# Same-engine ordering waits on the Vector queue in a hand-synchronised attention plus gated-FFN kernel with aliased SBUF regions

A Trainium2 kernel in raw Bass for eight cores, reviewed for correctness before it was run.

## The reference

~~~python
import numpy as np
import jax
import jax.numpy as jnp
def _softmax(x, axis=-1):
    return jax.nn.softmax(x, axis=axis)
def _gelu(x):
    return jax.nn.gelu(x, approximate=True)
def _silu(x):
    return jax.nn.silu(x)
def _sigmoid(x):
    return jax.nn.sigmoid(x)
def _layernorm(x, axis=-1, eps=1e-5):
    m = jnp.mean(x, axis=axis, keepdims=True)
    v = jnp.var(x, axis=axis, keepdims=True)
    return (x - m) / jnp.sqrt(v + eps)
def _scatter_add(tgt, idx, src, axis=0):
    return tgt.at[idx].add(src)
def _segment_sum(src, seg, n):
    return jax.ops.segment_sum(src, seg, n)
kernel_name = 'mk_sandwich_d1_jaxref_2048_1ad3da'
def setup_inputs(seed: int = 0):
    np.random.seed(seed)
    _w = jnp.asarray
    def _L0_attn_setup():
        import jax, jax.numpy as jnp
        import numpy as np
        HIDDEN_DIM = 2048
        NUM_HEADS = 16
        HEAD_DIM = HIDDEN_DIM // NUM_HEADS
        key = jax.random.key(seed)
        ks = jax.random.split(key, 5)
        B, S, D = (1, 2048, HIDDEN_DIM)
        scale = 1.0 / np.sqrt(D)
        return {'x': jax.random.normal(ks[0], (B, S, D), dtype=jnp.float32), 'w_q': jax.random.normal(ks[1], (D, D), dtype=jnp.float32) * scale, 'w_k': jax.random.normal(ks[2], (D, D), dtype=jnp.float32) * scale, 'w_v': jax.random.normal(ks[3], (D, D), dtype=jnp.float32) * scale, 'w_o': jax.random.normal(ks[4], (D, D), dtype=jnp.float32) * scale}
    _L0_attn_in = _L0_attn_setup()
    def _L0_ffn_setup():
        import jax, jax.numpy as jnp
        import numpy as np
        DIM_IN = 2048
        DIM_HIDDEN = 8192
        key = jax.random.key(seed)
        k_x, k_g, k_u, k_d = jax.random.split(key, 4)
        s_in = 1.0 / np.sqrt(DIM_IN)
        s_hid = 1.0 / np.sqrt(DIM_HIDDEN)
        x = jax.random.normal(k_x, (4, 2048, DIM_IN), dtype=jnp.float32)
        w_gate = jax.random.uniform(k_g, (DIM_HIDDEN, DIM_IN), jnp.float32, -s_in, s_in)
        w_up = jax.random.uniform(k_u, (DIM_HIDDEN, DIM_IN), jnp.float32, -s_in, s_in)
        w_down = jax.random.uniform(k_d, (DIM_IN, DIM_HIDDEN), jnp.float32, -s_hid, s_hid)
        return {'x': x, 'w_gate': w_gate, 'w_up': w_up, 'w_down': w_down}
    _L0_ffn_in = _L0_ffn_setup()
    _d = {
        "L0_attn_x": _L0_attn_in["x"],
        "L0_attn_w_q": _L0_attn_in["w_q"],
        "L0_attn_w_k": _L0_attn_in["w_k"],
        "L0_attn_w_v": _L0_attn_in["w_v"],
        "L0_attn_w_o": _L0_attn_in["w_o"],
        "L0_ffn_w_gate": _L0_ffn_in["w_gate"],
        "L0_ffn_w_up": _L0_ffn_in["w_up"],
        "L0_ffn_w_down": _L0_ffn_in["w_down"],
    }
    _x0 = _d["L0_attn_x"]
    _d["L0_attn_x"] = jax.random.normal(jax.random.fold_in(jax.random.key(seed), 1), (4, 2048, 2048), dtype=_x0.dtype)
    del _x0
    return _d
def reference(L0_attn_x, L0_attn_w_q, L0_attn_w_k, L0_attn_w_v, L0_attn_w_o, L0_ffn_w_gate, L0_ffn_w_up, L0_ffn_w_down):
    def _L0_attn_ref(x, w_q, w_k, w_v, w_o):
        import jax, jax.numpy as jnp
        import numpy as np
        HIDDEN_DIM = 2048
        NUM_HEADS = 16
        HEAD_DIM = HIDDEN_DIM // NUM_HEADS
        B, S, D = x.shape
        H, Hd = (NUM_HEADS, HEAD_DIM)
        q = (x @ w_q.T).reshape(B, S, H, Hd)
        k = (x @ w_k.T).reshape(B, S, H, Hd)
        v = (x @ w_v.T).reshape(B, S, H, Hd)
        scale = 1.0 / np.sqrt(Hd).astype(np.float32)
        scores = jnp.einsum('bqhd,bkhd->bhqk', q, k) * scale
        p = jax.nn.softmax(scores, axis=-1)
        o = jnp.einsum('bhqk,bkhd->bqhd', p, v).reshape(B, S, D)
        return o @ w_o.T
    def _L0_ffn_ref(x, w_gate, w_up, w_down):
        import jax, jax.numpy as jnp
        import numpy as np
        DIM_IN = 2048
        DIM_HIDDEN = 8192
        gate = jnp.einsum('bsd,hd->bsh', x, w_gate)
        up = jnp.einsum('bsd,hd->bsh', x, w_up)
        gated = jax.nn.silu(gate) * up
        return jnp.einsum('bsh,dh->bsd', gated, w_down)
    x = L0_attn_x
    x = x + _layernorm(_L0_attn_ref(_layernorm(x, axis=-1), L0_attn_w_q, L0_attn_w_k, L0_attn_w_v, L0_attn_w_o), axis=-1)
    x = x + _layernorm(_L0_ffn_ref(_layernorm(x, axis=-1), L0_ffn_w_gate, L0_ffn_w_up, L0_ffn_w_down), axis=-1)
    return x
~~~

## The kernel before

This version failed with a data race:

~~~text
RaceCondition: Single-core race (core 0)
WRITE(ta) without proper synchronization with prior op READ(ta) which is DVE instruction #118, but this WRITE is only synchronized with DVE instructions through #117.
Prior Instruction I-12065 : DVE TensorTensor out=[dt.bfloat16@tc0_set:[[1024, 128], [1, 1024]]] in=[dt.bfloat16@ta_set:[[1024, 128], [1, 1024]], dt.bfloat16@tb_set:[[1024, 128], [1, 1024]]] op=AluOpType.add  update:S[vT]++1
Current Instruction I-12067 : DVE TensorTensor out=[dt.bfloat16@ta_set:[[1024, 128], [1, 1024]]] in=[dt.bfloat16@pt_set+4096:[[5120, 128], [1, 1024]], dt.bfloat16@pt_set:[[5120, 128], [1, 1024]]] op=AluOpType.add  update:S[vT]++1
~~~

~~~python
import contextlib
import numpy as np
import concourse.bass as bass
import concourse.mybir as mybir
from concourse.bass_utils import run_bass_kernel_spmd
F32 = mybir.dt.float32
BF16 = mybir.dt.bfloat16
U8 = mybir.dt.uint8
AF = mybir.ActivationFunctionType
ALU = mybir.AluOpType
D = 2048
S = 2048
NQ = 1024
H = 16
NKC = 16
NTC = 16
NQC = 8
NHC = 64
EPS = 1e-5
QK = float(np.float32(1.0) / np.float32(np.sqrt(128.0)))
SH = 3.0
LN1T_O = 0
VT_O = 65536
OT_O = 131072
W_O = 163840
R_O = W_O + 12288
C_O = R_O + 34816
class Ctr:
    __slots__ = ("s", "n")
    def __init__(self, s):
        self.s = s
        self.n = 0
class Buf:
    __slots__ = ("h", "wid")
    def __init__(self, h, wid):
        self.h = h
        self.wid = wid
    def __call__(self, off, *dims):
        return bass.AP(self.h, off, [[self.wid, 128]] + [list(d) for d in dims])
    def r(self, off, n):
        return bass.AP(self.h, off, [[self.wid, 128], [1, n]])
def build_nc():
    nc = bass.Bass("TRN2", target_bir_lowering=False)
    xb = nc.dram_tensor("xb", [S, D], F32, kind="ExternalInput").ap()
    wq = nc.dram_tensor("wq", [H, 128, D], F32, kind="ExternalInput").ap()
    wk = nc.dram_tensor("wk", [H, 128, D], F32, kind="ExternalInput").ap()
    wv = nc.dram_tensor("wv", [4, 4, 128, D], F32, kind="ExternalInput").ap()
    wo = nc.dram_tensor("wo", [NKC, 128, D], F32, kind="ExternalInput").ap()
    wg = nc.dram_tensor("wg", [NHC, 128, D], F32, kind="ExternalInput").ap()
    wu = nc.dram_tensor("wu", [NHC, 128, D], F32, kind="ExternalInput").ap()
    wd = nc.dram_tensor("wd", [4, 16, 128, D], F32, kind="ExternalInput").ap()
    idn = nc.dram_tensor("idn", [128, 128], F32, kind="ExternalInput").ap()
    x2s = nc.dram_tensor("x2s", [NQ, D], F32).ap()
    out = nc.dram_tensor("out", [NQ, D], F32, kind="ExternalOutput").ap()
    es = contextlib.ExitStack()
    def at(name, off, wid, dt):
        with contextlib.ExitStack() as st:
            if off:
                st.enter_context(nc.sbuf_tensor("pad_" + name, [128, off], U8))
            h = st.enter_context(nc.sbuf_tensor(name, [128, wid], dt))
        return Buf(h, wid)
    PS = Buf(es.enter_context(nc.psum_tensor("ps", [128, 4096], F32)), 4096)
    LN1T = at("ln1t", LN1T_O, 32768, BF16)
    VT = at("vt", VT_O, 32768, BF16)
    OT = at("ot", OT_O, 16384, BF16)
    XS = at("xs", OT_O, 6144, F32)
    XN = at("xn", OT_O + 24576, 4096, BF16)
    W = at("w", W_O, 6144, BF16)
    WV = at("wvs", R_O, 16384, BF16)
    KT = at("kt", R_O, 4096, BF16)
    QT = at("qt", R_O + 8192, 2048, BF16)
    PT = at("pt", R_O + 12288, 5120, BF16)
    TA = at("ta", R_O + 22528, 1024, BF16)
    TB = at("tb", R_O + 24576, 1024, BF16)
    RB = at("rb", R_O + 26624, 1024, BF16)
    REC = at("rec", R_O + 28672, 512, F32)
    PVC = at("pvc", R_O + 30720, 1024, F32)
    TC0 = at("tc0", OT_O + 30720, 1024, BF16)
    TC1 = at("tc1", LN1T_O + 49152, 1024, BF16)
    IDENT = at("ident", C_O, 128, BF16)
    ONES = at("ones", C_O + 256, 128, BF16)
    ST = at("st", C_O + 512, 48, F32)
    MV = at("mv", C_O + 704, 8, F32)
    SDV = at("sdv", C_O + 736, 8, F32)
    FS = at("fs", C_O + 768, 192, F32)
    KON = at("kon", C_O + 1536, 2, F32)
    WO = [at("wo0", VT_O, 8192, BF16), at("wo1", VT_O + 16384, 8192, BF16),
          at("wo2", VT_O + 32768, 8192, BF16), at("wo3", LN1T_O, 8192, BF16)]
    XR = at("xr", LN1T_O + 16384, 6144, F32)
    XN3 = at("xn3", LN1T_O + 40960, 4096, BF16)
    TT = at("tt", LN1T_O + 53248, 2048, F32)
    LN3T = at("ln3t", R_O, 16384, BF16)
    WE = [at("we%d" % i, W_O + 4096 * i, 2048, BF16) for i in range(3)]
    WE += [at("we%d" % (3 + i), OT_O + 4096 * i, 2048, BF16) for i in range(3)]
    SIL = at("sil", OT_O + 12288, 2048, F32)
    RING = at("ring", OT_O, 16384, BF16)
    GA = at("ga", VT_O, 32768, BF16)
    GB = at("gb", LN1T_O, 32768, BF16)
    FO = at("fo", R_O, 12288, BF16)
    X2 = [at("x2_0", R_O + 24576, 2048, F32), at("x2_1", W_O, 2048, F32)]
    X2 += [at("x2_%d" % (2 + i), VT_O + 8192 * i, 2048, F32) for i in range(6)]
    def G(hc, off, n):
        return GA.r(1024 * hc + off, n) if hc < 32 else GB.r(1024 * (hc - 32) + off, n)
    def C(name):
        return Ctr(es.enter_context(nc.semaphore(name)))
    ops = {"t": [], "v": [], "s": [], "g": [], "y": []}
    past = {}
    def op(e, f, ctr=None, k=1):
        if ctr is None:
            ops[e].append(f)
            return None
        ctr.n += k
        ops[e].append(lambda eng, f=f, s=ctr.s, k=k: f(eng).then_inc(s, k))
        return ctr, ctr.n
    def wt(e, *toks):
        for tok in toks:
            if tok is None:
                continue
            c, v = tok
            if past.get((e, c), 0) >= v:
                continue
            past[(e, c)] = v
            ops[e].append(lambda eng, s=c.s, v=v: eng.wait_ge(s, v))
    def dma(e, dst, src, ctr):
        return op(e, lambda eng: eng.dma_start(dst, src), ctr, 16)
    def mm(dst, lhsT, rhs, start, stop, ctr=None):
        return op("t", lambda e: e.matmul(dst, lhsT, rhs, start=start, stop=stop), ctr)
    def act(dst, src, fn, ctr, bias=0.0, scale=1.0):
        return op("s", lambda e: e.activation(dst, src, fn, bias=bias, scale=scale), ctr)
    def copy_s(dst, src, ctr):
        return op("s", lambda e: e.activation(dst, src, AF.Copy), ctr)
    def tadd(dst, a, b, ctr):
        def f(e):
            with nc.allow_low_precision("bf16 softmax denominator tree"):
                return e.tensor_tensor(dst, a, b, ALU.add)
        return op("v", f, ctr)
    dI = C("dI")
    vK = C("vK")
    k_ident = dma("g", IDENT.r(0, 128), idn[:, :], dI)
    op("v", lambda e: e.memset(ONES.r(0, 128), 1.0))
    op("v", lambda e: e.memset(KON.r(0, 1), EPS))
    k_const = op("v", lambda e: e.memset(KON.r(1, 1), -SH), vK)
    wt("s", k_const)
    EPSC = KON.r(0, 1)
    NEGSH = KON.r(1, 1)
    dX = [C("dX%d" % i) for i in range(3)]
    dWV = [[C("dWV%d%d" % (i, c)) for c in range(4)] for i in range(2)]
    dW = [C("dW%d" % i) for i in range(3)]
    vB = C("vB")
    vM = C("vM")
    sSD = C("sSD")
    vRS = C("vRS")
    vXN = C("vXN")
    tT = C("tT")
    sT = C("sT")
    tV = C("tV")
    sV = C("sV")
    tG = C("tG")
    x_in, aggr, xnorm, xt_pe, lnt = {}, {}, {}, {}, {}
    bank_free = {b: None for b in range(8)}
    def x_load(tc):
        if tc >= 3:
            wt("y", xnorm[tc - 3])
        x_in[tc] = dma("y", XS.r((tc % 3) * 2048, 2048), xb[tc * 128:(tc + 1) * 128, :], dX[tc % 3])
    def row_aggr(p):
        wt("v", (vB, vB.n))
        return op("v", lambda e: e.bn_aggr(MV.r(p * 2, 2), ST.r(p * 24, 24)), vM)
    def row_rstd(p, tok):
        wt("s", tok)
        sd = act(SDV.r(p * 2, 1), MV.r(p * 2 + 1, 1), AF.Sqrt, sSD, bias=EPSC)
        wt("v", sd)
        rs = op("v", lambda e: e.reciprocal(SDV.r(p * 2 + 1, 1), SDV.r(p * 2, 1)), vRS)
        wt("v", rs)
        return rs
    def x_stats(tc):
        p, sl = tc % 2, tc % 3
        wt("v", x_in[tc])
        for c in range(4):
            op("v", lambda e, c=c: e.bn_stats(ST.r(p * 24 + c * 6, 6), XS.r(sl * 2048 + c * 512, 512)), vB)
        aggr[tc] = row_aggr(p)
    def x_norm(tc):
        p, sl = tc % 2, tc % 3
        row_rstd(p, aggr[tc])
        if tc >= 2:
            wt("v", xt_pe[tc - 2])
        xnorm[tc] = op("v", lambda e: e.tensor_scalar(
            XN.r(p * 2048, 2048), XS.r(sl * 2048, 2048), MV.r(p * 2, 1), SDV.r(p * 2 + 1, 1),
            ALU.subtract, ALU.mult), vXN)
    def x_transpose(tc):
        if tc == 0:
            wt("t", k_ident)
        wt("t", xnorm[tc])
        for q in range(4):
            wt("t", bank_free[q])
            for i in range(4):
                kc = 4 * q + i
                tok = mm(PS.r(q * 512 + i * 128, 128), XN.r((tc % 2) * 2048 + kc * 128, 128),
                         IDENT.r(0, 128), True, True, tT if i == 3 else None)
            wt("s", tok)
            bank_free[q] = copy_s(LN1T(4 * q * 2048 + tc * 128, (2048, 4), (1, 128)),
                                  PS(q * 512, (128, 4), (1, 128)), sT)
        xt_pe[tc] = tok
        lnt[tc] = bank_free[3]
    wv_in = {}
    def wv_load(g):
        for c in range(4):
            if g >= 2:
                wt("g", v_pe[(NTC - 1, g - 2)])
            wv_in[(g, c)] = dma("g", WV.r((g % 2) * 8192 + c * 2048, 2048), wv[g, c, :, :], dWV[g % 2][c])
    v_pe = {}
    v_sb = {}
    v_n = [0]
    def v_proj(tc, g):
        b = 4 + v_n[0] % 4
        v_n[0] += 1
        wt("t", lnt[tc], bank_free[b])
        for kc in range(NKC):
            if kc % 4 == 0:
                wt("t", wv_in[(g, kc // 4)])
            tok = mm(PS.r(b * 512, 512), LN1T.r(kc * 2048 + tc * 128, 128),
                     WV.r((g % 2) * 8192 + kc * 512, 512), kc == 0, kc == NKC - 1,
                     tV if kc == NKC - 1 else None)
        v_pe[(tc, g)] = tok
        wt("s", tok)
        bank_free[b] = v_sb[g] = copy_s(VT.r(g * 8192 + tc * 512, 512), PS.r(b * 512, 512), sV)
    w_in = {}
    w_done = {}
    def w_load(m):
        wt("g", w_done.get(m - 3))
        src = wq if m % 2 == 0 else wk
        w_in[m] = dma("g", W.r((m % 3) * 2048, 2048), src[m // 2, :, :], dW[m % 3])
    for tc in range(3):
        x_load(tc)
    wv_load(0)
    wv_load(1)
    for m in range(3):
        w_load(m)
    x_stats(0)
    x_stats(1)
    x_norm(0)
    x_transpose(0)
    x_load(3)
    x_stats(2)
    x_norm(1)
    for k in range(NTC):
        if k + 4 < NTC:
            x_load(k + 4)
        if k + 3 < NTC:
            x_stats(k + 3)
        if k + 2 < NTC:
            x_norm_later = k + 2
        else:
            x_norm_later = None
        if k == 0:
            x_transpose(1)
        if x_norm_later is not None:
            x_norm(x_norm_later)
        v_proj(k, 0)
        if k + 2 < NTC:
            x_transpose(k + 2)
        if k >= 4:
            v_proj(k - 4, 1)
    wv_load(2)
    for tc in range(12, NTC):
        v_proj(tc, 1)
    wv_load(3)
    for g in (2, 3):
        for tc in range(NTC):
            v_proj(tc, g)
    sG = C("sG")
    tS = C("tS")
    sE = C("sE")
    tPV = C("tPV")
    sPV = C("sPV")
    vT = C("vT")
    vR = C("vR")
    tD = C("tD")
    vRec = C("vRec")
    vO = C("vO")
    tO = C("tO")
    dWO = [C("dWO%d" % i) for i in range(4)]
    k_sb, q_sb = {}, {}
    rot = [0]
    def next_bank():
        rot[0] += 1
        return 6 + (rot[0] - 1) % 2
    def proj_group(h, gi):
        b = next_bank()
        m = 2 * h if gi < 2 else 2 * h + 1
        t0 = 512 * gi if gi < 2 else 512 * (gi - 2)
        for kc in range(NKC):
            if kc == 0:
                wt("t", bank_free[b], w_in[m])
            last = kc == NKC - 1
            tok = mm(PS.r(b * 512, 512), W.r((m % 3) * 2048 + kc * 128, 128),
                     LN1T.r(kc * 2048 + t0, 512), kc == 0, last, tG if last else None)
            if last:
                w_done[m] = tok
                wt("s", tok)
                if gi < 2:
                    dst = QT.r((h % 2) * 1024 + t0, 512)
                else:
                    dst = KT.r((h % 2) * 2048 + t0, 512)
                bank_free[b] = copy_s(dst, PS.r(b * 512, 512), sG)
                if gi < 2:
                    q_sb[(h, gi)] = bank_free[b]
                else:
                    k_sb[(h, gi - 2)] = bank_free[b]
            yield
    exp_tok, pv_tok, tree_tok, sum_tok, pvc_tok, o_tok = {}, {}, {}, {}, {}, {}
    def scores(h, i):
        pr = i % 2
        if i == 0:
            wt("t", q_sb[(h, 0)], q_sb[(h, 1)])
            wt("t", bank_free[0], bank_free[1])
        if i == 1:
            wt("t", bank_free[2], bank_free[3])
        if i % 4 == 0:
            wt("t", k_sb[(h, i // 4)])
        n = 16 * h + i
        if n >= 2:
            wt("t", exp_tok[n - 2])
        for hf in range(2):
            tok = mm(PS.r(pr * 1024 + hf * 512, 512), KT.r((h % 2) * 2048 + i * 128, 128),
                     QT.r((h % 2) * 1024 + hf * 512, 512), True, True, tS if hf else None)
        wt("s", tok)
        if n >= 5:
            wt("s", pv_tok[n - 5], tree_tok[(n - 5) // 2])
        exp_tok[n] = act(PT.r((n % 5) * 1024, 1024), PS.r(pr * 1024, 1024), AF.Exp, sE,
                         bias=NEGSH, scale=QK)
        bank_free[2 * pr] = bank_free[2 * pr + 1] = exp_tok[n]
    def pv(h, i):
        n = 16 * h + i
        if i == 0:
            wt("t", v_sb[h // 4], bank_free[4], bank_free[5])
        wt("t", exp_tok[n])
        for hf in range(2):
            tok = mm(PS.r((4 + hf) * 512, 512), VT.r((h // 4) * 8192 + i * 512 + (h % 4) * 128, 128),
                     PT.r((n % 5) * 1024 + hf * 512, 512), i == 0, i == 15, tPV if hf else None)
        pv_tok[n] = tok
        if i == 15:
            wt("s", tok)
            if h >= 1:
                wt("s", o_tok[(h - 1, 1)])
            pvc_tok[h] = copy_s(PVC.r(0, 1024), PS.r(2048, 1024), sPV)
            bank_free[4] = bank_free[5] = pvc_tok[h]
    def tree(h, i):
        n = 16 * h + i
        r = i // 4
        dst = TA if i % 4 == 1 else TB
        wt("v", exp_tok[n])
        tree_tok[n // 2] = tadd(dst.r(0, 1024), PT.r(((n - 1) % 5) * 1024, 1024),
                                PT.r((n % 5) * 1024, 1024), vT)
        if i % 4 != 3:
            return
        tc = TC0 if h < H - 1 else TC1
        if r == 0 and h == H - 1:
            wt("v", w_done[2 * H - 1])
        wt("v", tree_tok[n // 2])
        part = tadd((tc if r == 0 else TA).r(0, 1024), TA.r(0, 1024), TB.r(0, 1024), vT)
        if r == 0:
            return
        wt("v", part)
        if r == 1 and h >= 1:
            wt("v", den_tok[(h - 1, 1)])
        sum_tok[h] = tadd(RB.r(0, 1024), (tc if r == 1 else RB).r(0, 1024), TA.r(0, 1024), vR)
    den_tok = {}
    def denominators(h, hf, b):
        wt("t", sum_tok[h], bank_free[b])
        den_tok[(h, hf)] = tok = mm(PS.r(b * 512, 512), ONES.r(0, 128), RB.r(hf * 512, 512), True, True, tD)
        wt("v", tok)
        bank_free[b] = rec = op("v", lambda e: e.reciprocal(REC.r(0, 512), PS.r(b * 512, 512)), vRec)
        wt("v", rec, pvc_tok[h])
        o_tok[(h, hf)] = op("v", lambda e: e.tensor_tensor(
            OT.r(h * 1024 + hf * 512, 512), PVC.r(hf * 512, 512), REC.r(0, 512), ALU.mult), vO)
    wo_in = {}
    def wo_load(c, tok):
        wt("g", tok)
        wo_in[c] = dma("g", WO[c](0, (2048, 4), (1, 2048)),
                       bass.AP(wo.tensor, c * 4 * 128 * D, [[D, 128], [128 * D, 4], [1, D]]), dWO[c])
    OB = [6, 7, 2, 3, 4, 5]
    o_pe = {}
    def oproj(n, kc):
        qc, j = n // 4, n % 4
        b = OB[n % 6]
        if kc == 0:
            wt("t", bank_free[b])
        wt("t", wo_in[kc // 4], o_tok[(kc, 0 if qc < 4 else 1)])
        tok = mm(PS.r(b * 512, 512), OT.r(kc * 1024 + qc * 128, 128),
                 WO[kc // 4].r((kc % 4) * 2048 + j * 512, 512), kc == 0, kc == NKC - 1,
                 tO if kc == NKC - 1 else None)
        if kc == NKC - 1:
            o_pe[n] = tok
    for gi in range(6):
        for _ in proj_group(0, gi):
            pass
    FILL = [6, 5, 5, 6, 5, 5, 8, 8, 6, 5, 5, 6, 5, 5, 8, 8]
    for h in range(H):
        if h + 2 < H:
            if h == 0:
                w_load(3)
            w_load(2 * h + 4)
        if h + 1 < H:
            def fill_of(h=h):
                for gi in range(6):
                    for _ in proj_group(h + 1, gi):
                        yield
            fills = FILL
        else:
            def fill_of():
                for n in (0, 1):
                    for kc in range(12):
                        oproj(n, kc)
                        yield
            fills = [2, 2, 2, 2, 2, 1, 1, 0, 1, 1, 1, 1, 2, 2, 2, 2]
        fill = fill_of()
        for i in range(16):
            scores(h, i)
            if h >= 1 and i in (3, 6):
                if h + 1 < H:
                    denominators(h - 1, 0 if i == 3 else 1, next_bank())
                else:
                    denominators(h - 1, 0 if i == 3 else 1, 7)
            for _ in range(fills[i]):
                next(fill, None)
            if i >= 2:
                pv(h, i - 2)
            elif h >= 1:
                pv(h - 1, 14 + i)
            if i % 2:
                tree(h, i)
            if i == 6 and 1 <= h and h + 2 < H:
                w_load(2 * h + 5)
            elif i == 6 and h == 0:
                w_load(5)
            if i == 1 and h in (4, 8, 12):
                wo_load(h // 4 - 1, pv_tok[16 * h - 1])
        next(fill, None)
        if h == H - 2:
            wo_load(3, w_done[2 * H - 1])
    for kc in range(12, 15):
        oproj(0, kc)
    pv(H - 1, 14)
    for kc in range(12, 15):
        oproj(1, kc)
    pv(H - 1, 15)
    for n in (2, 3):
        for kc in range(15):
            oproj(n, kc)
        denominators(H - 1, n - 2, n - 2)
    for n in (4, 5):
        for kc in range(15):
            oproj(n, kc)
    dXR = [C("dXR%d" % i) for i in range(3)]
    dXS = [C("dXS%d" % i) for i in range(3)]
    vP = C("vP")
    sTT = C("sTT")
    vAd = C("vAd")
    vN3 = C("vN3")
    tT3 = C("tT3")
    sT3 = C("sT3")
    dWE = [C("dWE%d" % i) for i in range(6)]
    xr_in, x2_st, n3_tok, t3_pe, add_tok = {}, {}, {}, {}, {}
    ln3 = {}
    def xr_load(qc):
        sl = qc % 3
        if qc >= 3:
            wt("y", x2_st[qc - 3], n3_tok[qc - 3])
        else:
            wt("y", w_done[2 * H - 1])
        xr_in[qc] = dma("y", XR.r(sl * 2048, 2048), xb[qc * 128:(qc + 1) * 128, :], dXR[sl])
    def o_stats(n):
        b = OB[n % 6]
        wt("v", o_pe[n])
        op("v", lambda e: e.bn_stats(ST.r((n % 4) * 6, 6), PS.r(b * 512, 512)), vB)
    def o_chain(qc):
        sl, p = qc % 3, qc % 2
        rs = row_rstd(0, row_aggr(0))
        nm = op("v", lambda e: e.tensor_scalar(MV.r(4, 1), MV.r(0, 1), SDV.r(1, 1), -1.0, ALU.mult, ALU.mult), vP)
        wt("s", nm)
        tt = []
        for j in range(4):
            n = 4 * qc + j
            wt("s", add_tok.get((qc - 1, j)))
            b = OB[n % 6]
            tt.append(act(TT.r(j * 512, 512), PS.r(b * 512, 512), AF.Identity, sTT,
                          bias=MV.r(4, 1), scale=SDV.r(1, 1)))
            bank_free[b] = tt[-1]
        wt("v", xr_in[qc])
        def add(j):
            wt("v", tt[j])
            o = sl * 2048 + j * 512
            add_tok[(qc, j)] = op("v", lambda e: e.tensor_tensor(
                XR.r(o, 512), XR.r(o, 512), TT.r(j * 512, 512), ALU.add), vAd)
        def stats(j):
            wt("v", add_tok[(qc, j)])
            op("v", lambda e: e.bn_stats(ST.r(24 + j * 6, 6), XR.r(sl * 2048 + j * 512, 512)), vB)
        add(0)
        add(1)
        stats(0)
        add(2)
        stats(1)
        add(3)
        stats(2)
        stats(3)
        wt("y", add_tok[(qc, 3)])
        x2_st[qc] = dma("y", x2s[qc * 128:(qc + 1) * 128, :], XR.r(sl * 2048, 2048), dXS[sl])
        row_rstd(1, row_aggr(1))
        if qc >= 2:
            wt("v", t3_pe[qc - 2])
        n3_tok[qc] = op("v", lambda e: e.tensor_scalar(
            XN3.r(p * 2048, 2048), XR.r(sl * 2048, 2048), MV.r(2, 1), SDV.r(3, 1),
            ALU.subtract, ALU.mult), vN3)
        if qc + 3 < NQC:
            xr_load(qc + 3)
    def t3(qc, q):
        b = q % 2
        wt("t", n3_tok[qc], bank_free[b])
        for i in range(4):
            kc = 4 * q + i
            tok = mm(PS.r(b * 512 + i * 128, 128), XN3.r((qc % 2) * 2048 + kc * 128, 128),
                     IDENT.r(0, 128), True, True, tT3 if i == 3 else None)
        t3_pe[qc] = tok
        wt("s", tok)
        bank_free[b] = copy_s(LN3T(4 * q * 1024 + qc * 128, (1024, 4), (1, 128)),
                              PS(b * 512, (128, 4), (1, 128)), sT3)
        ln3[qc] = bank_free[b]
    we_in, we_done = {}, {}
    def we_load(m, tok=None):
        wt("g", tok, we_done.get(m - 6))
        src = wg if m % 2 == 0 else wu
        we_in[m] = dma("g", WE[m % 6].r(0, 2048), src[m // 2, :, :], dWE[m % 6])
    for qc in range(3):
        xr_load(qc)
    for m in range(3):
        we_load(m, w_done[2 * H - 1])
    for n in range(6):
        oproj(n, 15)
        o_stats(n)
        if n == 3:
            o_chain(0)
    for n in range(6, 4 * NQC):
        qc, j = n // 4, n % 4
        if qc >= 2:
            t3(qc - 2, j)
        for kc in range(NKC):
            oproj(n, kc)
        o_stats(n)
        if j == 3:
            o_chain(qc)
    for m in range(3, 6):
        we_load(m, o_pe[4 * NQC - 1])
    tE = C("tE")
    sS = C("sS")
    vG = C("vG")
    e_n = [0]
    sil_free = {}
    e_pe = [None]
    def eproj(hc, kind, hf, banks):
        m = 2 * hc + kind
        b = banks[e_n[0] % len(banks)]
        e_n[0] += 1
        wt("t", we_in[m], bank_free[b], ln3[4 * hf + 3])
        for kc in range(NKC):
            last = kc == NKC - 1
            tok = mm(PS.r(b * 512, 512), WE[m % 6].r(kc * 128, 128),
                     LN3T.r(kc * 1024 + hf * 512, 512), kc == 0, last, tE if last else None)
        we_done[m] = e_pe[0] = tok
        return b, tok
    def gated(hc, hf, gb, ub):
        sl = (2 * hc + hf) % 4
        wt("s", gb[1], sil_free.get(sl))
        bank_free[gb[0]] = sil = act(SIL.r(sl * 512, 512), PS.r(gb[0] * 512, 512), AF.Silu, sS)
        wt("v", ub[1], sil)
        bank_free[ub[0]] = sil_free[sl] = op("v", lambda e: e.tensor_tensor(
            G(hc, hf * 512, 512), SIL.r(sl * 512, 512), PS.r(ub[0] * 512, 512), ALU.mult), vG)
        return sil_free[sl]
    B6 = [2, 3, 4, 5, 6, 7]
    B8 = [0, 1, 2, 3, 4, 5, 6, 7]
    tq = 0
    for hf in range(2):
        for hc in range(3):
            gb = eproj(hc, 0, hf, B6)
            if hf == 0 and hc < 2:
                t3(6, tq)
                tq += 1
            ub = eproj(hc, 1, hf, B6)
            if hf == 0 and hc < 2:
                t3(6, tq)
                tq += 1
            gated(hc, hf, gb, ub)
        if hf == 0:
            for q in range(4):
                t3(7, q)
    for m in range(6, 12):
        we_load(m)
    e_n[0] = 0
    for hc in range(3, NHC):
        gbs = [eproj(hc, 0, hf, B8) for hf in range(2)]
        ubs = [eproj(hc, 1, hf, B8) for hf in range(2)]
        for hf in range(2):
            g_tok = gated(hc, hf, gbs[hf], ubs[hf])
        for m in (2 * hc + 6, 2 * hc + 7):
            if m < 2 * NHC:
                we_load(m)
    dRG = [C("dRG%d" % i) for i in range(8)]
    dX2s = [C("dY%d" % i) for i in range(NQC)]
    dO = [C("dO%d" % i) for i in range(NQC)]
    tF = C("tF")
    tFq = C("tFq")
    sF = C("sF")
    vF = C("vF")
    sX = C("sX")
    vY = C("vY")
    SLOT = [5, 6, 7, 0, 1, 2, 3, 4]
    ring_in, ring_done = {}, {}
    def ring_load(n):
        if n < 3:
            wt("g", o_pe[4 * NQC - 1])
        elif n < 8:
            wt("g", e_pe[0], g_tok)
        else:
            wt("g", ring_done[n - 8])
        ring_in[n] = dma("g", RING.r(SLOT[n % 8] * 2048, 2048), wd[n // 16, n % 16, :, :], dRG[n % 8])
    def x2_load(qc, tok):
        wt("y", tok, x2_st[qc])
        return dma("y", X2[qc].r(0, 2048), x2s[qc * 128:(qc + 1) * 128, :], dX2s[qc])
    for n in range(8):
        ring_load(n)
    x2_in = {0: x2_load(0, e_pe[0]), 1: x2_load(1, e_pe[0])}
    def fmm(j, n, i, qc, ctr=None):
        hc = 4 * (n % 16) + i
        return mm(PS.r(qc * 512, 512), G(hc, qc * 128, 128), RING.r(SLOT[n % 8] * 2048 + i * 512, 512),
                  hc == 0, hc == NHC - 1, ctr)
    for j in range(4):
        X = 2 if j < 3 else 6
        for q in range(16 - X):
            n = 16 * j + q
            wt("t", ring_in[n])
            for i in range(4):
                for qc in range(NQC):
                    if q == 0 and i == 0:
                        wt("t", bank_free[qc])
                        if j == 0 and qc == 0:
                            wt("t", g_tok)
                    tok = fmm(j, n, i, qc, tFq if (i == 3 and qc == NQC - 1) else None)
            ring_done[n] = tok
            if n + 8 < 64:
                ring_load(n + 8)
            if j == 3 and q in (3, 5):
                for qc in ((2, 3, 4, 5) if q == 3 else (6, 7)):
                    x2_in[qc] = x2_load(qc, tok)
        for q in range(16 - X, 16):
            wt("t", ring_in[16 * j + q])
        for qc in range(NQC):
            for q in range(16 - X, 16):
                n = 16 * j + q
                for i in range(4):
                    end = q == 15 and i == 3
                    tok = fmm(j, n, i, qc, tF if end else (tFq if qc == NQC - 1 and i == 3 else None))
                if qc == NQC - 1:
                    ring_done[n] = tok
            done = tok
            wt("v", done)
            st = op("v", lambda e, qc=qc, j=j: e.bn_stats(FS.r(qc * 24 + j * 6, 6), PS.r(qc * 512, 512)), vB)
            if j < 3:
                wt("s", st)
                bank_free[qc] = copy_s(FO.r(qc * 1536 + j * 512, 512), PS.r(qc * 512, 512), sF)
                continue
            p = qc % 2
            wt("v", st)
            ag = op("v", lambda e, qc=qc, p=p: e.bn_aggr(MV.r(p * 2, 2), FS.r(qc * 24, 24)), vM)
            row_rstd(p, ag)
            nm = op("v", lambda e, p=p: e.tensor_scalar(
                MV.r(4 + p, 1), MV.r(p * 2, 1), SDV.r(p * 2 + 1, 1), -1.0, ALU.mult, ALU.mult), vP)
            wt("s", nm, x2_in[qc])
            halves = [(1536, 512), (0, 768), (768, 768)]
            xs = [act(X2[qc].r(o, w), X2[qc].r(o, w), AF.Identity, sX, bias=MV.r(4 + p, 1)) for o, w in halves]
            wt("v", (sF, sF.n))
            for (o, w), t in zip(halves, xs):
                wt("v", t)
                src = PS.r(qc * 512, 512) if o == 1536 else FO.r(qc * 1536 + o, w)
                y_tok = op("v", lambda e, o=o, w=w, src=src, p=p, qc=qc: e.scalar_tensor_tensor(
                    X2[qc].r(o, w), src, SDV.r(p * 2 + 1, 1), X2[qc].r(o, w), ALU.mult, ALU.add), vY)
            wt("y", y_tok)
            dma("y", out[qc * 128:(qc + 1) * 128, :], X2[qc].r(0, 2048), dO[qc])
        if j < 3:
            for n in (16 * j + 14, 16 * j + 15):
                ring_load(n + 8)
    for qc in range(NQC):
        wt("y", (dO[qc], 16))
    with nc.Block() as block:
        @block.tensor
        def _(eng):
            for f in ops["t"]:
                f(eng)
        @block.vector
        def _(eng):
            for f in ops["v"]:
                f(eng)
        @block.scalar
        def _(eng):
            for f in ops["s"]:
                f(eng)
        @block.gpsimd
        def _(eng):
            for f in ops["g"]:
                f(eng)
        @block.sync
        def _(eng):
            for f in ops["y"]:
                f(eng)
    es.close()
    return nc
_NC_CACHE = [None]
def _layouts(w_q, w_k, w_v, w_o, w_gate, w_up, w_down):
    def rows(wm, n):
        return np.ascontiguousarray(wm.reshape(n, 128, NKC, 128).transpose(0, 3, 2, 1)).reshape(n, 128, D)
    wv_t = np.ascontiguousarray(
        w_v.reshape(4, 512, 4, 4, 128).transpose(0, 2, 4, 3, 1)).reshape(4, 4, 128, D)
    wo_t = np.ascontiguousarray(w_o.reshape(D, NKC, 128).transpose(1, 2, 0))
    wd_t = np.ascontiguousarray(
        w_down.reshape(4, 512, 16, 4, 128).transpose(0, 2, 4, 3, 1)).reshape(4, 16, 128, D)
    return rows(w_q, H), rows(w_k, H), wv_t, wo_t, rows(w_gate, NHC), rows(w_up, NHC), wd_t
def kernel(L0_attn_x, L0_attn_w_q, L0_attn_w_k, L0_attn_w_v, L0_attn_w_o,
           L0_ffn_w_gate, L0_ffn_w_up, L0_ffn_w_down):
    x = np.asarray(L0_attn_x, dtype=np.float32)
    wq_t, wk_t, wv_t, wo_t, wg_t, wu_t, wd_t = _layouts(
        np.asarray(L0_attn_w_q, np.float32), np.asarray(L0_attn_w_k, np.float32),
        np.asarray(L0_attn_w_v, np.float32), np.asarray(L0_attn_w_o, np.float32),
        np.asarray(L0_ffn_w_gate, np.float32), np.asarray(L0_ffn_w_up, np.float32),
        np.asarray(L0_ffn_w_down, np.float32))
    if _NC_CACHE[0] is None:
        _NC_CACHE[0] = build_nc()
    nc = _NC_CACHE[0]
    shared = {"wq": wq_t, "wk": wk_t, "wv": wv_t, "wo": wo_t, "wg": wg_t, "wu": wu_t, "wd": wd_t,
              "idn": np.eye(128, dtype=np.float32)}
    in_maps = []
    for core in range(8):
        b, half = core // 2, core % 2
        own = x[b, half * NQ:(half + 1) * NQ, :]
        oth = x[b, (1 - half) * NQ:(2 - half) * NQ, :]
        m = dict(shared)
        m["xb"] = np.ascontiguousarray(np.concatenate([own, oth], axis=0))
        in_maps.append(m)
    res = run_bass_kernel_spmd(nc, in_maps, core_ids=list(range(8)))
    full = np.empty((4, S, D), np.float32)
    for core in range(8):
        b, half = core // 2, core % 2
        full[b, half * NQ:(half + 1) * NQ, :] = res.results[core]["out"]
    return full
~~~

## The change

The kernel runs layernorm, 16-head attention, output projection, a second normalised residual and a SiLU-gated FFN on eight cores. Cross-engine and same-engine dependencies are expressed through semaphore tokens. The change orders reuse of Vector-engine scratch: the statistics slots `ST`, the softmax denominator tree buffers `TA`/`TB`/`TC0`/`RB`, and the reciprocal buffer `REC`. Each new write first waits for the engine's own earlier readers, which removes the reported race on `TA`.

~~~diff
--- before.py
+++ after.py
@@ -173,9 +173,9 @@
         wt("v", rs)
         return rs
     def x_stats(tc):
         p, sl = tc % 2, tc % 3
-        wt("v", x_in[tc])
+        wt("v", x_in[tc], aggr.get(tc - 2))
         for c in range(4):
             op("v", lambda e, c=c: e.bn_stats(ST.r(p * 24 + c * 6, 6), XS.r(sl * 2048 + c * 512, 512)), vB)
         aggr[tc] = row_aggr(p)
     def x_norm(tc):
@@ -347,9 +347,9 @@
     def tree(h, i):
         n = 16 * h + i
         r = i // 4
         dst = TA if i % 4 == 1 else TB
-        wt("v", exp_tok[n])
+        wt("v", exp_tok[n], (vT, vT.n), (vR, vR.n))
         tree_tok[n // 2] = tadd(dst.r(0, 1024), PT.r(((n - 1) % 5) * 1024, 1024),
                                 PT.r((n % 5) * 1024, 1024), vT)
         if i % 4 != 3:
             return
@@ -367,9 +367,9 @@
     den_tok = {}
     def denominators(h, hf, b):
         wt("t", sum_tok[h], bank_free[b])
         den_tok[(h, hf)] = tok = mm(PS.r(b * 512, 512), ONES.r(0, 128), RB.r(hf * 512, 512), True, True, tD)
-        wt("v", tok)
+        wt("v", tok, (vO, vO.n))
         bank_free[b] = rec = op("v", lambda e: e.reciprocal(REC.r(0, 512), PS.r(b * 512, 512)), vRec)
         wt("v", rec, pvc_tok[h])
         o_tok[(h, hf)] = op("v", lambda e: e.tensor_tensor(
             OT.r(h * 1024 + hf * 512, 512), PVC.r(hf * 512, 512), REC.r(0, 512), ALU.mult), vO)
~~~

## The check

The check is the build for the chip, then a run in the instruction-level simulator with its race detector on. The run must end, and the outputs must be finite and agree with the reference within bounds. The ways it can end:

A. it passes
B. a data race: two accesses to the same memory (SBUF, PSUM or DRAM) that nothing orders, a PSUM bank conflict among them
C. a semaphore race: a wait that different increments can meet, or an increment or clear that is not ordered with a wait and can change what the wait sees
D. deadlock or hang: instructions wait on each other for ever, whether the build finds the cycle, the simulator stops, or the run times out
E. NaN or inf turns up in an output or on the way
F. wrong values: finite, but they differ from the reference by more than the check allows
G. a read of memory that was never written or still holds another tile's data, or an access out of bounds
H. the build refuses the kernel: no space, an operand or instruction that the hardware rules do not allow, or a check of the builder such as low-precision accumulation
I. the chip stops the program with an error

## The review, before the run

The earlier report says the write was "synchronized with DVE instructions through #117". So the detector works on happens-before order with engine prefixes, and a wait on a late compute token covers the compute before it on that engine. DVE #118 is the first `part` add: 3 memsets + 80 statistics + 32 norm ops + 2 tree adds, then this one. Phase 1 therefore already ran clean.

**Changed lines**
- `TA`/`TB`/`TC0`/`RB`: `wt("v", exp_tok[n], (vT, vT.n), (vR, vR.n))` covers the last `part` and `sum` before each tree add. Inside a trip, `tree_tok` and `part` are waited. The PE reads of `RB` are covered by `den_tok[(h - 1, 1)]`, issued at i=6 and needed at i=7. Safe.
- `REC`: `(vO, vO.n)` covers the previous multiply that read it, including the back-to-back final pair. Safe.
- `ST`: `aggr.get(tc - 2)` was already implied through the Sqrt round trip. Harmless.

**Deadlock and semaphores**
- Every token waited on comes from an op emitted earlier, and each queue is in order, so emission order is a valid schedule.
- Each DMA semaphore has one transfer in flight: `dW` behind `w_done[m - 3]`, `dWE` behind `we_done[m - 6]`, `dRG` behind `ring_done[n - 8]`, and `dXS` behind the `xr_load` wait.
- `FILL` sums to 96 = 6×16, and denominators fall at group boundaries (16 and 32 steps). Banks 6 and 7 are never taken from an open group. At h=15, `oproj(1, 0)` starts at i=8, after both bank-7 denominators.

**Other reuse**
- `PT` has five slots, guarded by `pv_tok[n-5]` and its tree token. `PVC` is guarded by `o_tok[(h-1,1)]`. Safe.
- In `o_chain`, `MV`, `SDV` and `ST` reuse is covered by the `vB` self-wait or the Sqrt round trip. Safe.
- `LN3T` over `KT`..`PVC`: ACT waits for PE, which waited on `n3_tok`, later than the last DVE multiply. Safe.
- `X2[2..7]` over `GA`: loads at q=3 and q=5 follow hc 15 and hc 23, matching 32768 and 49152 bytes. Safe.
- `RING` over `WE`/`SIL`: waits `e_pe[0], g_tok`. Safe.

**Least trusted place: `GB` over `XR`**
- `XR` occupies `LN1T_O + 16384` to `+40960`. `GB` starts at `LN1T_O` with 2048 bytes per hc, so hc 40..51 overwrite `XR`.
- `XR` is also the source of the store `x2_st[qc] = dma("y", x2s[...], XR.r(sl * 2048, 2048), dXS[sl])`.
- Slot reuse waits on those stores only through `xr_load`: `wt("y", x2_st[qc - 3], n3_tok[qc - 3])`. With qc = 3..7 that covers stores 0..4.
- Stores 5, 6 and 7 are the last ones from slots 2, 0 and 1. Their only waiter is `x2_load`, on the sync queue, emitted after all gated products.
- The DVE write in `gated` waits `wt("v", ub[1], sil)`. Behind that lie PE, `we_in`, `bank_free` and `ln3[7]`, then `n3_tok[7]`. None includes `dXS`. `n3_tok[7]` proves that DVE finished reading `XR`, not that the DMA did.
- The first exposed write is `G(40, 0, 512)`, into slot 0, against the store for qc=6.
- In time the stores should finish long before. The Trainium skill's page on DMA bandwidth and descriptors makes the full completion semaphore the only ordering a kernel author has for DMA, and no wait on it reaches DVE. A happens-before detector that compares addresses should report a write after an unsynchronised DMA read.

**Numerics and layouts**
- Weight reorderings match the matmul operands for q/k, v, o, gate/up and down.
- Exp uses a fixed shift of 3 on roughly unit-variance scores, so it stays finite. Bf16 rounding should stay around a percent.
- `FO`, `FS` and `x2s` are written before they are read.

The main doubt is whether the detector compares aliased regions by address and tracks DMA source reads.

A 0.17, B 0.74, C 0.01, D 0.02, E 0.01, F 0.02, G 0.01, H 0.01, I 0.01

Forecast: B

## The result

The version failed with a data race.

~~~text
RaceCondition: Single-core race (core 0)
WRITE(gb) without proper synchronization with prior op READ(xr) that updates dXS0 to 48, but this WRITE only waited on dXS0 >= 32. The prior op is SDMA packets on HWDGE queue of SP (qSPDynamicHW) engines 0,1,2,3,4,5,6,7,8,9,10,11,12,13,14,15 (#30 on engine 0).
Prior Instruction I-16250 :  SP DMACopy out=[dt.float32@x2s_set+1572864:[[2048, 128], [1, 2048]]] in=[dt.float32@xr_set:[[6144, 128], [1, 2048]]] queue=qSPDynamicHW mode=Copy oob_is_err=True cce_op=AluOpType.bypass single_packet=False ant_dge_precooked=True  update:S[dXS0]+=16
Current Instruction I-13401 : DVE TensorTensor out=[dt.bfloat16@gb_set+8192:[[32768, 128], [1, 512]]] in=[dt.float32@sil_set:[[2048, 128], [1, 512]], dt.float32@ps_set+3072:[[4096, 128], [1, 512]]] op=AluOpType.mult  update:S[vG]++1
~~~

## The repair

A later version passed the same check. Against the failing version:

~~~diff
--- before.py
+++ after.py
@@ -596,6 +596,9 @@
         we_load(m)
     e_n[0] = 0
     for hc in range(3, NHC):
+        if hc == 32:
+            for qc in range(NQC):
+                wt("v", x2_st[qc])
         gbs = [eproj(hc, 0, hf, B8) for hf in range(2)]
         ubs = [eproj(hc, 1, hf, B8) for hf in range(2)]
         for hf in range(2):
~~~

## Why

**The fault.** `gated` writes FFN activations into `GB`, which reuses the bytes of `XR`. The DMA stores that read `XR` are not all waited for on the way to that write.

The overlap comes from two declarations. `XR = at("xr", LN1T_O + 16384, 6144, F32)` covers bytes 16384 to 40960 past `LN1T_O`, in three slots of 8192 bytes. `GB = at("gb", LN1T_O, 32768, BF16)` gives each `hc` from 32 upward 2048 bytes. So `hc` 40..43 overwrite slot 0, 44..47 slot 1 and 48..51 slot 2.

**Reading the message.**
- The prior op writes `x2s_set+1572864`. One row chunk is 128 × 2048 = 262144 elements, so this is the store for `qc` = 6, from slot 6 % 3 = 0. Slot 0 is stored at `qc` = 0, 3 and 6, which takes `dXS0` to 16, 32 and 48. That is the "updates dXS0 to 48".
- The current op writes `gb_set+8192`. Since 8192 / 1024 = 8, this is `G(40, 0, 512)`. Its PSUM operand `ps_set+3072` is bank 6. `e_n` is 37 × 4 = 148 on entry to `hc` = 40, so the gate groups take banks 4 and 5 and the up groups 6 and 7. Bank 6 is the up group of `hf` = 0, which agrees.
- The "only waited on dXS0 >= 32" comes from `wt("y", x2_st[qc - 3], n3_tok[qc - 3])` in `xr_load(6)`, which waits for store 3. The Vector engine inherits that through `xr_in[6]`. No later `xr_load` exists to wait for store 6.

The write itself waits `wt("v", ub[1], sil)`. The chain behind it runs through matmuls, weight loads and `ln3[7]` back to `n3_tok[7]`. That shows the Vector engine has finished reading `XR`; it says nothing of stores 5, 6 and 7. The waits in `x2_load` name `x2_st[qc]`, but on the sync queue and after every `gated` call.

The three changed lines did not create this. They order `ST`, the tree buffers and `REC`. The earlier version stopped at `ta`, before this point; with the tree waits in place the run went on and met a race whose lines were already there.

**The repair.** At `hc == 32` the Vector queue runs `wt("v", x2_st[qc])` for all eight stores. This precedes `G(40, 0, 512)` in an in-order queue, and each token is a DMA's full completion count, so the missing edge is supplied rather than hidden. It adds no cycle: the stores depend only on earlier work.

Only the tokens for `qc` = 5, 6 and 7 are missing without it. The other five are already implied by the `xr_load` chain. The place is also eight trips earlier than `XR` needs, since `hc` 32..39 fall on `wo3`.

**Not settled.** Only slot 0 was reported. By the code, slots 1 and 2 (stores 7 and 5) were exposed in the same way. A repair with only those three tokens, placed at `hc == 40`, is not run. The runs also do not show whether the `REC` line was needed.

## On a chip

On a chip the store could in principle send overwritten bytes to `x2s`, because the Trainium skill's page on DMA bandwidth and descriptors gives only the full completion semaphore as proof that a DMA is done. By the code, roughly 2,600 matmuls of 512 columns separate the store for `qc` = 6 from the write at `hc` = 40, while that page's cost fit gives a 1 MiB store a few microseconds, so harm in practice is very unlikely. No run on a chip is shown.

## The review in hindsight

The forecast was right, and for the reported reason. The deciding step was to list what `xr_load` waits for: "With qc = 3..7 that covers stores 0..4", which leaves stores 5, 6 and 7 without a waiter before the sync-queue reload. It then followed the Vector write's waits back to `n3_tok[7]` and separated two readers of `XR`: "`n3_tok[7]` proves that DVE finished reading `XR`, not that the DMA did."

It also predicted the exact pair, `G(40, 0, 512)` against the store for `qc` = 6, which the offsets 8192 and 1572864 in the message confirm. Its stated doubt, whether the detector matches aliased tensors by address and tracks DMA source reads, was a fair one: the earlier message concerned a single tensor, `ta`. The result answers both with yes. No flaw shows that affected the outcome. "None includes `dXS`" is too broad as written, since the message shows that the write had inherited `dXS0 >= 32`; it holds for stores 5, 6 and 7.

## What to carry to other kernels

When a ring of buffers is drained by DMA and each slot's store is waited for only by the next load into that slot, the last stores of the ring have no waiter. If other tensors later reuse those bytes, list every reader of the old tensor, DMA sources included, and find a wait that proves each one complete and reaches the new writer. A token from a compute engine that read the same buffer does not stand in for the DMA. After one reported race is repaired, the next run may get further and meet races that were there all along.
